# A change to a kernel

A Trainium2 kernel in raw Bass. Each change is traced through the code before it is run; then its result is given, and at the end why.

## The inputs

From the reference program:

~~~python
kernel_name = 'mk_vit_tower_postln_d1_tok_img768_r4_7d75a7'
~~~

The reference program's inputs, by name, type and shape:

~~~text
x: float32 [64, 3, 224, 224]
L0_tok_cls_token: float32 [1, 1, 192]
L0_tok_W: float32 [192, 6912]
L0_tok_b: float32 [192]
L0_attn_W_attn: float32 [192, 576]
L0_attn_b_attn: float32 [576]
L0_attn_W_proj: float32 [192, 192]
L0_attn_b_proj: float32 [192]
L0_ffn_ln1_g: float32 [192]
L0_ffn_ln1_b: float32 [192]
L0_ffn_qkv_w: float32 [576, 192]
L0_ffn_proj_w: float32 [192, 192]
L0_ffn_proj_b: float32 [192]
L0_ffn_ln2_g: float32 [192]
L0_ffn_ln2_b: float32 [192]
L0_ffn_gate_w: float32 [8, 192]
L0_ffn_gate_b: float32 [8]
L0_ffn_w1: float32 [8, 768, 192]
L0_ffn_b1: float32 [8, 768]
L0_ffn_w2: float32 [8, 192, 768]
L0_ffn_b2: float32 [8, 192]
~~~

## The kernel

This version passes the check below. Parts that the changes do not touch are left out, as marked.

~~~python
from contextlib import ExitStack
import numpy as np
import concourse.bass as bass
from concourse import mybir
F32 = mybir.dt.float32
I32 = mybir.dt.int32
ALU = mybir.AluOpType
ACT = mybir.ActivationFunctionType
AX_X = mybir.AxisListType.X
P = 128
BATCH, CHANNELS, SIDE = 64, 3, 224
IMGS = BATCH * CHANNELS
# ... lines 13 to 19 left out
DIM = 192
SEQ = BINS + 1
# ... lines 22 to 27 left out
TOKENS = BATCH * SEQ
HEADS, HEAD = 12, 16
KH = DIM // 2
# ... lines 31 to 34 left out
LANES = 4
LANE = P // LANES
# ... lines 37 to 123 left out
def at_least(eng, sem, n):
    if not (isinstance(n, int) and n <= 0):
        eng.wait_ge(sem, n)
# ... lines 127 to 157 left out
def spectrum(nc, ctx, sem, xh, table, dft_in, power, w_tok, wt, wt_in, load_constants):
# ... lines 159 to 187 left out
    def program_sync(sp):
# ... lines 189 to 200 left out
        all_but_one, last_row = slice(0, FREQ - 1), slice(FREQ - 1, FREQ)
# ... lines 202 to 254 left out
    def program_tensor(pe):
        pe.wait_ge(dft_in_s, 16)
        by_columns = lambda count: (slice(0, COL_GROUP), slice(COL_GROUP, count))
# ... lines 258 to 360 left out
def tokens_of_rings(nc, ctx, sem, rank_row, swaps, index_in, a, table, raw, wt, wt_in, x_all, spare, W, xT, spectrum_done, ring_done, store_ring):
# ... lines 362 to 390 left out
    turned, batch_set, batch_mm = sem("turned"), sem("batch_set"), sem("batch_mm")
# ... lines 392 to 453 left out
    def program_tensor(pe):
        pe.wait_ge(wt_in, 16 * CHANNELS)
        def turn(b, j):
# ... lines 457 to 467 left out
            last.then_inc(turned, 1)
# ... lines 469 to 502 left out
    def program_scalar(act):
        def batch_copies(b, j):
# ... lines 505 to 509 left out
            act.wait_ge(turned, b + 1)
# ... lines 511 to 603 left out
                                                in0=kept, scalar=swaps[:, 1, bass.ds(2 * n + half, 1)], in1=other,
                                                op0=ALU.mult, op1=ALU.add)
            last.then_inc(points_done, 1)
            if isinstance(n, int) and j == 1:
                add_cls()
            if isinstance(n, int) and j == CHUNKS - 1:
                add_positions()
            q, chunk = j // CHUNKS, j % CHUNKS
            if q >= 1 and chunk == FINISH_AT:
                finish(pair - 1, q - 1)
            for h in range(2):
                if chunk == K_AT + h:
                    batch_k(pair, h)
        by_pairs(dve, step)
        finish(PAIRS - 1, PAIRS - 1)
        for h in range(2):
            batch_k(PAIRS, h)
    def done(eng):
        eng.wait_ge(cls_stored, 16)
        eng.wait_ge(tok_stored, 32)
        eng.wait_ge(turned, PAIRS + 1)
    return program_sync, program_pool, program_tensor, program_scalar, program_vector, done, store_tokens
LOGIT_BANK = (2, 5, 6)
def busy_work(pe, W, bank, count):
    wide = bank.rearrange("p (r n) -> p r n", n=P)
    for _ in range(count):
        pe.matmul(wide, W["identity"], W["all_ones"][:, None, :].to_broadcast([P, 4, P]), start=True, stop=True)
class Chain:
    def __init__(self, eng, sem, per):
        self.eng, self.sem, self.per = eng, sem, per
    def begin(self, item):
        self.base, self.n = item * self.per, 0
    def did(self, ins):
        self.n += 1
        return ins.then_inc(self.sem, 1)
    def wait(self):
        self.eng.wait_ge(self.sem, self.base + self.n)
    def end(self):
        assert self.n == self.per, self.n
def attention_buffers(sb, space):
    sizes = [AUNITS // 2 * UI * DIM, 2 * 2 * DIM, 4 * 2 * HEADS * SEQ, 2 * LANES * P, 2 * 2 * DIM]
    at = [sum(sizes[:n]) for n in range(6)]
    v_half = lambda buf: buf.rearrange("p (u r g e) -> p u r g e", u=AUNITS // 2, g=2, r=LANES)
    return {
        "v_own": [v_half(space[0:HS, at[0]:at[1]]), v_half(sb("v_own", [HS, sizes[0]])[:])],
        "v": space[:, at[1]:at[2]].rearrange("p (r n) -> p r n", r=2),
        "s": space[:, at[2]:at[3]].rearrange("p (r h t) -> p r h t", r=4, t=SEQ),
        "pT": space[0:HS, at[3]:at[4]].rearrange("p (r n) -> p r n", r=2),
        "o": space[:, at[4]:at[5]].rearrange("p (r h d) -> p r h d", r=2, d=HEAD),
        "mx": sb("mx", [P, AUNITS, 2 * HEADS]),
        "rs": sb("rs", [P, AUNITS, 2 * HEADS]),
        "st": sb("st", [P, TT, 6]),
        "mv": sb("mv", [P, TT, 2]),
        "st_next": sb("st_next", [P, TT, 6]),
        "mv_next": sb("mv_next", [P, TT, 2]),
    }
def inverse_root(pool, W, var, sem, done_before):
    pool.tensor_scalar(var, var, EPS, None, ALU.add).then_inc(sem, 1)
    pool.wait_ge(sem, done_before + 1)
    pool.tensor_tensor(var, var, W["minus_half"][:, :, None].to_broadcast([P, var.shape[1], 1]), ALU.pow
                       ).then_inc(sem, 1)
def statistics(dve, c, x, st, mv, sem):
    for t in range(c * 3, c * 3 + 3):
        last = dve.bn_stats(st[:, t, :], x[:, t, :])
    last.then_inc(sem, 1)
    dve.wait_ge(sem, 2 * c + 1)
    for t in range(c * 3, c * 3 + 3):
        last = dve.bn_aggr(mv[:, t, :], st[:, t, :])
    last.then_inc(sem, 1)
def normalise(dve, c, x, mv, out, powed, sem):
    dve.wait_ge(powed, 2 * (c + 1))
    for t in range(c * 3, c * 3 + 3):
        last = dve.tensor_scalar(out[:, t, :], x[:, t, :], mv[:, t, 0:1], mv[:, t, 1:2], ALU.subtract, ALU.mult)
    last.then_inc(sem, 1)
def attention(sem, name, W, B, layer, raw, x_all, ready):
    S = lambda n: sem(f"{name}_{n}")
    psum = W["psum"]
    xT, q, k_own, v_own, v, s, mx, rs = W["xT"], W["q"], W["k_own"], B["v_own"], B["v"], B["s"], B["mx"], B["rs"]
    pT, o, st, mv = B["pT"], B["o"], B["st"], B["mv"]
    L1 = layer == 1
# ... lines 684 to 690 stand in the diff
        "x_tr", "xT", "qk_mm", "q_act", "k_dve", "k_act")]
    v_mm, v_out, own_mm, v_done = S("v_mm"), S("v_out"), S("own_mm"), S("v_done")
    t_tr, tT_done, twice = [S(n) if L1 else None for n in ("t_tr", "tT", "twice")]
    stat0, pow0 = [S(n) if not L1 else None for n in ("stat0", "pow0")]
    xin_done = W["xin_done"]
    sc_mm, maxed, less, exped, summed = S("sc"), S("maxed"), S("less"), S("exp"), S("sum")
    p_tr, pT_done, av, o_done, o_tr, oT_done = S("p_tr"), S("pT"), S("av"), S("o"), S("o_tr"), S("oT")
    proj, z_done, stat1, pow1, normed = S("proj"), S("z"), S("stat1"), S("pow1"), S("normed")
    lanes = xT[0:KH].rearrange("p h (b s) -> p h b s", s=LANE)
    def images_of(c):
        first, last = [min(BATCH, n * TC // SEQ) for n in (c, c + 1)]
        return first, BATCH if c == NC - 1 else last
    def lane_parts(c):
        at, end = c * TC, min((c + 1) * TC, TOKENS)
        parts = []
        while at < end:
            whole = (end - at) // SEQ if at % SEQ == 0 else 0
            n = whole * SEQ if whole else min(SEQ - at % SEQ, end - at)
            parts.append((at - c * TC, at // SEQ, max(whole, 1), at % SEQ, SEQ if whole else n))
            at += n
        return parts
    def qk_complete(eng):
        if L1:
            eng.wait_ge(q_act, NC * 2)
            eng.wait_ge(k_dve, NC)
            eng.wait_ge(k_act, NC)
        else:
            eng.wait_ge(W["q_out"], BINS // 2 + 1)
            eng.wait_ge(W["k_out"], 2 * (BINS // 2 + 1))
    def by_units(parts, tile_part=None):
        tiles = 0
        for t in range(G + 4):
            for lag, f in parts:
                if lag <= t < G + lag:
                    f(t - lag)
            if tile_part and t >= G + 1:
                while tiles < TT and (t == G + 3 or (output_units(tiles) <= t - 4 and (t > G + 1 or tiles < 4))):
                    tile_part(tiles)
                    tiles += 1
    def output_units(t):
        return min(G, -(-(t + 1) * P // UT))
    def image(u, g, r):
        return (u * 2 + g) * LANES + r
    def program_sync(sp):
        if not L1:
            ready(sp)
            for c in range(NC):
                full = min((c + 1) * 3, TOKENS // P)
                sp.dma_start(x_all[:, c * 3:full, :],
                             raw[c * TC:full * P, :].rearrange("(t p) e -> p t e", p=P)).then_inc(raw_in[c], 16)
            sp.dma_start(x_all[0:TAIL, TT - 1, :], raw[SHARE_T * P:TOKENS, :]).then_inc(raw_in[NC - 1], 16)
        else:
            sp.wait_ge(sc_mm, G)
            for e in range(EXPERTS):
                sp.dma_start(W["w1_buf"][:, e], W["w1"][:, e]).then_inc(W["w1_in"], 16)
    def program_pool(pool):
        pool.wait_ge(W["in"], W["in_n"])
        pool.wait_ge(W["fills_set"], 2)
        for c in range(NC if L1 else NC + 1):
            if c < NC:
                pool.wait_ge(stat1, 2 * (c + 1))
                inverse_root(pool, W, mv[:, c * 3:c * 3 + 3, 1:2], pow1, 2 * c)
            if not L1 and c >= 1:
                pool.wait_ge(stat0, 2 * c)
                inverse_root(pool, W, B["mv_next"][:, c * 3 - 3:c * 3, 1:2], pow0, 2 * (c - 1))
            if L1:
                pool.wait_ge(z_done, 3 * (c + 1))
                part = slice(c * 3, c * 3 + 3)
                pool.tensor_tensor(x_all[:, part, :], z[:, part, :], x_all[:, part, :], ALU.add).then_inc(twice, 1)
    def program_tensor(pe):
        pe.wait_ge(W["in"], W["in_n"])
        def x_transposes(c):
            pe.wait_ge(xin_done, c + 1)
            for h in range(2):
                at_least(pe, xT_done, 2 * c - 1 + h if c else 0)
                for i in range(3):
                    last = pe.transpose(psum[0:KH, X_BANK + h, i * P:(i + 1) * P], xin[:, c * 3 + i, h * KH:(h + 1) * KH],
                                        W["identity"])
                last.then_inc(x_tr, 1)
        def projections(c):
            pe.wait_ge(xT_done, 2 * (c + 1))
            first, last_img = images_of(c)
            n = (last_img - first) * SEQ
            for t in (2, 3, 0, 1):
                if c and t < 2:
                    pe.wait_ge(q_act, 2 * c - 1 + t)
                elif c:
                    pe.wait_ge(k_dve if t == 2 else k_act, c)
                for h in range(2):
                    last = pe.matmul(psum[0:KH, QK_BANK[t], 0:n].rearrange("p (b s) -> p b s", s=SEQ),
                                     W["wqk"][:, h, t * KH:(t + 1) * KH], lanes[:, h, first:last_img, 0:SEQ],
                                     start=(h == 0), stop=(h == 1))
                last.then_inc(qk_mm, 1)
        def project_v(u):
# ... lines 785 to 791 stand in the diff
                    first = image(u, g, 0) * LANE
                    last = pe.matmul(psum[:, V_BANK, g * DIM:(g + 1) * DIM], xT[0:rows, h, first:first + P],
                                     W["wv"][0:rows, h, :], start=(h == 0), stop=(h == 1))
            last.then_inc(v_mm, 1)
        def own_values(u):
            if L1 and u == 0:
                qk_complete(pe)
            pe.wait_ge(v_out, u + 1)
            at_least(pe, v_done, u)
            for r in range(LANES):
                lane = slice(r * LANE, r * LANE + SEQ)
                last = pe.matmul(psum[0:HS, OWN_BANK + r, 0:2 * DIM], W["spread"][lane, :], v[lane, u % 2, :],
                                 start=True, stop=True)
            last.then_inc(own_mm, 1)
        def scores(u):
            if L1 and u == 0:
                reach = image(u, 1, LANES - 1) * SEQ + LANE
                c = next(c for c in range(NC) if images_of(c)[1] * SEQ >= reach)
                pe.wait_ge(q_act, 2 * (c + 1))
                pe.wait_ge(k_dve, c + 1)
                pe.wait_ge(k_act, c + 1)
            at_least(pe, less, u)
            for g in range(2):
                for h in range(2):
                    for r in range(LANES):
                        first = image(u, g, r) * SEQ
                        last = pe.matmul(psum[r * LANE:(r + 1) * LANE, SCORE_BANK, (g * 2 + h) * HS:(g * 2 + h + 1) * HS],
                                         q[:, h, first:first + LANE], k_own[:, h, :, first:first + SEQ],
                                         start=True, stop=True)
            last.then_inc(sc_mm, 1)
# ... lines 822 to 827 stand in the diff
            last.then_inc(p_tr, 1)
        def values(u):
            pe.wait_ge(v_done, u + 1)
            pe.wait_ge(pT_done, u + 1)
            at_least(pe, o_done, u)
            for g in range(2):
                for h in range(2):
                    for r in range(LANES):
                        at = (g * 2 + h) * P + r * LANE
                        last = pe.matmul(psum[r * LANE:(r + 1) * LANE, VALUE_BANK, (g * 2 + h) * KH:(g * 2 + h + 1) * KH],
                                         pT[:, u % 2, at:at + LANE],
                                         v_own[u // (G // 2)][:, u % (G // 2), r, g, h * KH:(h + 1) * KH], start=True, stop=True)
# ... lines 840 to 846 stand in the diff
                                    o[:, u % 2, n * HPH:(n + 1) * HPH, :].rearrange("p h d -> p (h d)"), W["identity"])
            last.then_inc(o_tr, 1)
        def out_projection(t):
            if t == 0:
                pe.wait_ge(W["pads_set"], 17)
                pe.wait_ge(v_done, G)
            pe.wait_ge(oT_done, output_units(t))
            at_least(pe, z_done, t - 3)
            for h in range(2):
                last = pe.matmul(psum[:, OUT_BANK + t % 4, 0:DIM], xT[0:KH + h, h, t * P:(t + 1) * P],
                                 W["wp"][0:KH + h, h, :], start=(h == 0), stop=(h == 1))
            last.then_inc(proj, 1)
        def t_transposes(c):
            pe.wait_ge(normed, c + 1)
            at_least(pe, tT_done, 2 * c)
            for h in range(2):
                for i in range(3):
                    last = pe.transpose(psum[0:KH, h, i * P:(i + 1) * P],
                                        W["normed"][:, c * 3 + i, h * KH:(h + 1) * KH], W["identity"])
            last.then_inc(t_tr, 1)
        def router_logits(c):
            pe.wait_ge(tT_done, 2 * (c + 1))
            for t in range(c * 3, c * 3 + 3):
                for h in range(2):
                    last = pe.matmul(psum[:, LOGIT_BANK[c], t * EXPERTS:(t + 1) * EXPERTS], W["tT"][:, h, t * P:(t + 1) * P],
                                     W["gate"][:, h, :], start=(h == 0), stop=(h == 1))
            last.then_inc(W["logits_mm"], 1)
        if L1:
            x_transposes(0)
            x_transposes(1)
            projections(0)
            x_transposes(2)
            projections(1)
            projections(2)
# ... lines 881 to 887 stand in the diff
            pe.wait_ge(o_done, G)
            pe.wait_ge(pT_done, G)
            for c in range(NC + 1):
                if c < NC:
                    busy_work(pe, W, psum[:, VALUE_BANK + 1, :], (1, 2, 0)[c])
                    t_transposes(c)
                if c >= 1:
                    router_logits(c - 1)
        else:
            pe.wait_ge(less, G)
            busy_work(pe, W, psum[:, SCORE_BANK, :], 7)
    def program_scalar(act):
        act.wait_ge(W["in"], W["in_n"])
        def copy_xT(c):
            for h in range(2):
                act.wait_ge(x_tr, 2 * c + h + 1)
                for at, img, count, pos, n in lane_parts(c):
                    last = act.activation(lanes[:, h, img:img + count, pos:pos + n],
                                          psum[0:KH, X_BANK + h, at:at + count * n].rearrange("p (b s) -> p b s", s=n),
                                          ACT.Identity, scale=W["g1"][:, h:h + 1], bias=W["b1"][:, h:h + 1])
                last.then_inc(xT_done, 1)
        def copy_q(c):
            first, last_img = images_of(c)
            for t in range(2):
                act.wait_ge(qk_mm, c * 4 + t + 3)
                act.activation(q[:, t, first * SEQ:last_img * SEQ], psum[0:KH, QK_BANK[t], 0:(last_img - first) * SEQ], ACT.Copy
                               ).then_inc(q_act, 1)
        def place_last_heads(c):
            first, last_img = images_of(c)
            act.wait_ge(qk_mm, c * 4 + 2)
            for i in range(HPH):
                last = act.activation(k_own[:, 1, i, first * SEQ:last_img * SEQ],
                                      psum[0:KH, QK_BANK[3], 0:(last_img - first) * SEQ], ACT.Identity,
                                      scale=W["own"][:, i:i + 1])
            last.then_inc(k_act, 1)
        def copy_v(u):
            act.wait_ge(v_mm, u + 1)
            at_least(act, own_mm, u - 1)
            act.activation(v[:, u % 2, :], psum[:, V_BANK, 0:2 * DIM], ACT.Copy).then_inc(v_out, 1)
        def exponent(u):
            act.wait_ge(less, u + 1)
            act.activation(s[:, u % 4], s[:, u % 4], ACT.Exp, scale=SCALE).then_inc(exped, 1)
        def copy_pT(u):
            act.wait_ge(p_tr, u + 1)
            at_least(act, av, u - 1)
            act.activation(pT[:, u % 2, :], psum[0:HS, TURN_BANK, 0:LANES * P], ACT.Copy).then_inc(pT_done, 1)
        def copy_oT(u):
            act.wait_ge(o_tr, u + 1)
            turned = psum[0:KH, BACK_BANK, 0:LANES * P].rearrange("p (g h r t) -> p h g r t", g=2, h=2, r=LANES)
            for h in range(2):
                last = act.activation(
                    xT[0:KH, h, u * UT:(u + 1) * UT].rearrange("p (g r t) -> p g r t", g=2, r=LANES),
                    turned[:, h, :, :, 0:SEQ], ACT.Copy)
            last.then_inc(oT_done, 1)
        if L1:
            copy_xT(0)
            copy_xT(1)
            place_last_heads(0)
            copy_q(0)
            copy_xT(2)
            place_last_heads(1)
# ... lines 949 to 955 stand in the diff
                for h in range(2):
                    act.activation(W["tT"][:, h, c * TC:(c + 1) * TC], psum[0:KH, h, 0:TC], ACT.Identity,
                                   scale=W["g2"][:, h:h + 1], bias=W["b2"][:, h:h + 1]).then_inc(tT_done, 1)
                store_rows(act, c)
    def store_rows(act, c):
        act.wait_ge(normed, c + 1)
        full = min((c + 1) * 3, SHARE_T)
        for to, cols in ((slice(0, DIM), slice(0, DIM)), (slice(DIM, DIM + REST), slice(0, REST))):
            act.dma_start(W["rows_n"][c * TC:full * P, to].rearrange("(t p) e -> p t e", p=P),
                          W["normed"][:, c * 3:full, cols]).then_inc(W["rows_stored"], 16)
            if c == NC - 1:
                act.dma_start(W["rows_n"][SHARE_T * P:TOKENS, to], W["normed"][0:TAIL, SHARE_T, cols]
                              ).then_inc(W["rows_stored"], 16)
    def program_vector(dve):
        dve.wait_ge(W["in"], W["in_n"])
        def place_k(c):
            first, last_img = images_of(c)
            n = (last_img - first) * SEQ
            dve.wait_ge(qk_mm, c * 4 + 1)
            dve.tensor_tensor(k_own[:, 0, :, first * SEQ:last_img * SEQ],
                              psum[0:KH, QK_BANK[2], None, 0:n].to_broadcast([KH, HPH, n]),
                              W["own"][:, :, None].to_broadcast([KH, HPH, n]), ALU.mult).then_inc(k_dve, 1)
        if L1:
            for c in range(NC):
                place_k(c)
        marks = 1 if L1 else 2
        def mask_and_max(u):
            dve.wait_ge(sc_mm, u + 1)
            at_least(dve, p_tr, u - 3)
            scores = psum[:, SCORE_BANK, 0:2 * HEADS * SEQ].rearrange("p (h t) -> p h t", t=SEQ)
            if not L1:
                dve.tensor_tensor(s[:, u % 4], scores, W["causal"][:, None, :].to_broadcast([P, 2 * HEADS, SEQ]), ALU.add
                                  ).then_inc(maxed, 1)
                dve.wait_ge(maxed, marks * u + 1)
                scores = s[:, u % 4]
            dve.tensor_reduce(mx[:, u, :], scores, AX_X, ALU.max).then_inc(maxed, 1)
            dve.wait_ge(maxed, marks * (u + 1))
            dve.tensor_tensor(s[:, u % 4], scores, mx[:, u, :, None].to_broadcast([P, 2 * HEADS, SEQ]), ALU.subtract
                              ).then_inc(less, 1)
        def sums(u):
            dve.wait_ge(exped, u + 1)
            dve.tensor_reduce(rs[:, u, :], s[:, u % 4], AX_X, ALU.add).then_inc(summed, 1)
            dve.wait_ge(summed, 2 * u + 1)
            dve.reciprocal(rs[:, u, :], rs[:, u, :]).then_inc(summed, 1)
        def share_out(u):
            dve.wait_ge(av, u + 1)
            dve.wait_ge(summed, 2 * (u + 1))
            at_least(dve, o_tr, u - 1)
            dve.tensor_tensor(o[:, u % 2], psum[:, VALUE_BANK, 0:2 * DIM].rearrange("p (h d) -> p h d", d=HEAD),
                              rs[:, u, :, None].to_broadcast([P, 2 * HEADS, HEAD]), ALU.mult).then_inc(o_done, 1)
        def place_v(u):
            dve.wait_ge(own_mm, u + 1)
            for r in range(0, LANES, 2):
                last = dve.tensor_tensor(v_own[u // (G // 2)][:, u % (G // 2), r:r + 2],
                                         psum[0:HS, OWN_BANK + r:OWN_BANK + r + 2, 0:2 * DIM].rearrange(
# ... lines 1011 to 1017 stand in the diff
                    dve.wait_ge(raw_in[c], 32 if c == NC - 1 else 16)
                for t in range(c * 3, c * 3 + 3):
                    dve.wait_ge(proj, t + 1)
                    dve.tensor_tensor(z[:, t, :], psum[:, OUT_BANK + t % 4, 0:DIM], x_all[:, t, :], ALU.add
                                      ).then_inc(z_done, 1)
                dve.wait_ge(z_done, 3 * (c + 1))
                statistics(dve, c, z, st, mv, stat1)
            if 1 <= c <= NC:
                normalise(dve, c - 1, z, mv, W["normed"] if L1 else x_all, pow1, normed)
                if not L1:
                    dve.wait_ge(normed, c)
                    statistics(dve, c - 1, x_all, B["st_next"], B["mv_next"], stat0)
            if not L1 and c >= 2:
                normalise(dve, c - 2, x_all, B["mv_next"], W["normed"], pow0, xin_done)
        dve.wait_ge(normed, NC)
    def done(eng):
        eng.wait_ge(normed, NC)
        if L1:
            eng.wait_ge(tT_done, 2 * NC)
            eng.wait_ge(twice, NC)
    return program_sync, program_pool, program_tensor, program_scalar, program_vector, done
def experts(nc, ctx, sem, W, x_all, rows_n, sums, out, attention_done):
    sb = lambda n, shape, dt=F32: ctx.enter_context(nc.sbuf_tensor(f"moe_{n}", shape, dt))
    S = lambda n: sem(f"moe_{n}")
    w1, normed = W["w1_buf"], W["normed"]
    w2 = W["w2_buf"]
    rowin = sb("rowin", [P, 4, DIM + REST])
    rowT = sb("rowT", [P, 2, THIRDS, P])
    w1_now = sb("w1_now", [P, 2, W1_COLS])
    hT = W["z"].rearrange("p t e -> p (t e)")[:, 0:2 * HIDDEN].rearrange("p (r n) -> p r n", r=2)
    y = sb("y", [P, 4, DIM])
    logits = sb("logits", [P, TT, EXPERTS])
    top = sb("top", [P, TT, 8])
    topi = sb("topi", [P, TT, 8], mybir.dt.uint32)
    topf = sb("topf", [P, TT, TOPK])
    e21 = sb("e21", [P, TT])
    den = sb("den", [P, TT])
    share = sb("share", [P, TT, TOPK])
    pick = sb("pick", [P, TOPK, TT, EXPERTS])
    cw = sb("cw", [P, TT, EXPERTS])
    cwT = sb("cwT", [EXPERTS, TPAD])
    both = sb("both", [P, TT + 1, EXPERTS])
    earlier = sb("earlier", [P, 2, TT + 1, EXPERTS])
    count = sb("count", [P, EXPERTS])
    over = sb("over", [P, EXPERTS, TT])
    tiles = sb("tiles", [P, EXPERTS])
    upto = sb("upto", [P, EXPERTS, EXPERTS])
    end = sb("end", [P, EXPERTS])
    start = sb("start", [P, EXPERTS])
    place = sb("place", [P, TT, EXPERTS])
    picked = sb("picked", [P, TOPK, TT, EXPERTS])
    shared = sb("shared", [P, TOPK, TT, EXPERTS])
    slot_f = sb("slot_f", [P, TOPK, TT])
    slot = sb("slot", [P, TOPK, TT], I32)
    at_i = sb("at_i", [P, 2, TOPK * TT], I32)
    at_f = sb("at_f", [P, 2, TOPK * TT])
    at_lane = W["tT_all"].rearrange("p a n -> p (a n)").rearrange("p (n m) -> p n m", m=P)
    at_tile = sb("at_tile", [P, TOPK * TT, MT])
    sent = sb("sent", [P, TOPK * TT, 2, MT])
    unused = sb("unused", [P, MT])
    source = sb("source", [P, MT], I32)
    target = sb("target", [P, MT], I32)
    slot_share = sb("slot_share", [P, MT])
    past = sb("past", [1, MT, EXPERTS])
    tile_f = sb("tile_f", [1, MT])
    tile_expert = sb("tile_expert", [1, MT], I32)
    st = sb("st", [P, TT, 6])
    mv = sb("mv", [P, TT, 2])
    psum = W["psum"]
    w2_in, route_mm, route, e_done, counted, slot_done = (
        S("w2_in"), S("route_mm"), S("route"), S("e_done"), S("counted"), S("slot"))
    row_in, x_tr, rowT_done, w1_set, h_mm, g_done, y_mm, y_done = (
        [S(f"row_in{i}") for i in range(4)], S("x_tr"), S("rowT"), S("w1_set"), S("h_mm"), S("g_done"),
        S("y_mm"), S("y"))
    marked, found, rows_known, base_stored = S("marked"), S("found"), S("rows_known"), S("base_stored")
    added = [S(f"added{half}") for half in range(2)]
    other = W["tT_all"].rearrange("p a n -> p (a n)")[:, 0:TT * DIM].rearrange("p (t e) -> p t e", e=DIM)
    back_in = [S(f"back_in{c}") for c in range(NC)]
    cw_set, cw_tr, cwT_done, b2_mm, biased = S("cw_set"), S("cw_tr"), S("cwT"), S("b2_mm"), S("biased")
    stat, powed, final, out_done = S("stat"), S("pow"), S("final"), S("out")
    STORED = 16 * (2 * NC + 2)
    AHEAD = 5
    ROW_HALVES, ROW_BANKS, HIDDEN_BANK, Y_BANKS = (slice(0, REST), slice(REST, P)), (0, 1), 2, (6, 7)
# ... lines 1101 to 1117 left out
    def program_sync(sp):
# ... lines 1119 to 1122 left out
        def by_chunks(c):
            full = min((c + 1) * 3, SHARE_T)
            return slice(c * TC, full * P), slice(c * 3, full)
        sp.wait_ge(W["fills_set"], 1)
        sp.dma_start(sums[0][TOKENS:TOKENS + P, :], W["zeros"]).then_inc(base_stored, 16)
        rest = (TOKENS + P) % P
        sp.dma_start(sums[1][0:TOKENS + P - rest, :].rearrange("(t p) e -> p t e", p=P),
                     W["zeros"][:, None, :].to_broadcast([P, TT, DIM])).then_inc(base_stored, 16)
        sp.dma_start(sums[1][TOKENS + P - rest:TOKENS + P, :], W["zeros"][0:rest, :]).then_inc(base_stored, 16)
        for c in range(NC):
            sp.wait_ge(biased, 3 * (c + 1))
            rows, tiles_of = by_chunks(c)
            sp.dma_start(sums[0][rows, :].rearrange("(t p) e -> p t e", p=P), x_all[:, tiles_of, :]).then_inc(base_stored, 16)
        sp.dma_start(sums[0][SHARE_T * P:TOKENS, :], x_all[0:TAIL, SHARE_T, :]).then_inc(base_stored, 16)
        for half, to in enumerate((x_all, other)):
            sp.wait_ge(added[half], 16 * MT // 2)
            for c in range(NC):
                rows, tiles_of = by_chunks(c)
                sp.dma_start(to[:, tiles_of, :], sums[half][rows, :].rearrange("(t p) e -> p t e", p=P)
                             ).then_inc(back_in[c], 16)
            sp.dma_start(to[0:TAIL, SHARE_T, :], sums[half][SHARE_T * P:TOKENS, :]).then_inc(back_in[NC - 1], 16)
# ... lines 1144 to 1151 left out
    def program_pool(pool):
# ... lines 1153 to 1159 left out
        def add(i):
# ... lines 1161 to 1165 left out
            pool.indirect_dma_start(out=sums[i % 2], out_offset=bass.IndirectOffsetOnAxis(ap=target[:, i, None], axis=0),
# ... lines 1167 to 1183 left out
        last = pe.matmul(counts, W["all_ones"], earlier[:, (LEVELS - 1) % 2].rearrange("p t e -> p (t e)"),
                         start=False, stop=True)
# ... lines 1186 to 1265 left out
    def program_vector(dve):
        attention_done(dve)
        dve.wait_ge(W["in"], W["in_n"])
        def top_two(n):
            part = slice(n * 3, n * 3 + 3)
# ... lines 1271 to 1410 left out
        for c in range(NC + 1):
            if c < NC:
                dve.wait_ge(back_in[c], 64 if c == NC - 1 else 32)
                part = slice(c * 3, c * 3 + 3)
# ... lines 1415 to 1425 left out
def build(nc, a, out):
    dram = lambda name, rows, cols: nc.dram_tensor(name, (rows, cols), F32, kind="Internal").ap()
# ... lines 1428 to 1430 left out
    sums = [dram(f"result_rows{half}", TOKENS + P, DIM) for half in range(2)]
    with ExitStack() as ctx:
        sem = lambda name: ctx.enter_context(nc.semaphore(name))
# ... lines 1434 to 1487 left out
        psum = ctx.enter_context(nc.psum_tensor("psum", [P, 8, 512], F32))
# ... lines 1489 to 1511 left out
        moe_p = experts(nc, ctx, sem, moe, x_all, rows_n, sums, out, att1[-1])
# ... lines 1513 to 1599 left out
~~~

## The check

Each version is built for the chip and then run in the instruction-level simulator with its race detector on. The run must end, and the outputs must be finite and agree with the reference within bounds. A version can fail by a data race, a semaphore race, a deadlock, NaN or inf, wrong values, a read of memory that it has not written, or a refusal by the build. The simulator fills memory that was never written with NaN and refuses most reads of bytes that still belong to an earlier tile.

## Change 1, to the kernel above

~~~diff
--- before.py
+++ after.py
@@ -684,7 +684,7 @@
     xin = W["normed"] if L1 else x_all
     z = W["z"] if L1 else x_all
     G = AUNITS
-    SCORE_BANK, TURN_BANK, VALUE_BANK, V_BANK, BACK_BANK, OWN_BANK = 0, 1, 2, 3, 3, 4
+    SCORE_BANK, TURN_BANK, VALUE_BANK, V_BANK, BACK_BANK, OWN_BANK = 0, 1, 2, 3, 1, 4
     X_BANK, QK_BANK, OUT_BANK = 4, (6, 7, 1, 2), 4
     raw_in = [S(f"raw_in{c}") for c in range(NC)] if not L1 else None
     x_tr, xT_done, qk_mm, q_act, k_dve, k_act = [S(n) if L1 else None for n in (
@@ -785,7 +785,6 @@
             if L1:
                 pe.wait_ge(xT_done, 2 * min(NC, -(-(u + 1) * UT // TC)))
             at_least(pe, v_out, u)
-            at_least(pe, oT_done, u - 4)
             for g in range(2):
                 for h in range(2):
                     rows = KH if L1 else KH + h
@@ -822,6 +821,7 @@
         def p_transposes(u):
             pe.wait_ge(exped, u + 1)
             at_least(pe, pT_done, u)
+            at_least(pe, oT_done, u - 1)
             for n in range(LANES):
                 last = pe.transpose(psum[0:HS, TURN_BANK, n * P:(n + 1) * P],
                                     s[:, u % 4, n * HPH:(n + 1) * HPH, :].rearrange("p h t -> p (h t)"), W["identity"])
@@ -840,7 +840,7 @@
             last.then_inc(av, 1)
         def o_transposes(u):
             pe.wait_ge(o_done, u + 1)
-            pe.wait_ge(v_out, min(G, u + 5))
+            pe.wait_ge(pT_done, min(G, u + 2))
             at_least(pe, oT_done, u)
             for n in range(LANES):
                 last = pe.transpose(psum[0:KH, BACK_BANK, n * P:(n + 1) * P],
@@ -881,7 +881,7 @@
         else:
             pe.wait_ge(W["pads_set"], 17)
             qk_complete(pe)
-        by_units([(1, scores), (0, project_v), (1, own_values), (2, p_transposes), (3, values), (4, o_transposes)],
+        by_units([(1, scores), (3, values), (1, own_values), (4, o_transposes), (0, project_v), (2, p_transposes)],
                  out_projection)
         if L1:
             pe.wait_ge(less, G)
@@ -949,7 +949,7 @@
             copy_q(1)
             place_last_heads(2)
             copy_q(2)
-        by_units([(0, copy_v), (1, exponent), (2, copy_pT), (4, copy_oT)])
+        by_units([(4, copy_oT), (1, exponent), (0, copy_v), (2, copy_pT)])
         if L1:
             for c in range(NC):
                 act.wait_ge(t_tr, c + 1)
@@ -1011,7 +1011,7 @@
                                              "p r (g e) -> p r g e", g=2),
                                          W["own_v"][:, None, None, :].to_broadcast([HS, 2, 2, DIM]), ALU.mult)
             last.then_inc(v_done, 1)
-        by_units([(1, mask_and_max), (2, sums), (1, place_v), (3, share_out)])
+        by_units([(1, mask_and_max), (3, share_out), (2, sums), (1, place_v)])
         for c in range(NC + 1 if L1 else NC + 2):
             if c < NC:
                 if not L1:
~~~

### Trace

1. Hunks in order.
- BACK_BANK goes from 3 to 1, which is TURN_BANK; V_BANK 3 is now alone.
- `project_v` loses `at_least(pe, oT_done, u - 4)`.
- `p_transposes` gains `at_least(pe, oT_done, u - 1)`.
- `o_transposes` swaps `v_out >= min(G, u + 5)` for `pT_done >= min(G, u + 2)`.
- PE trip order becomes scores(t-1), values(t-3), own_values(t-1), o_transposes(t-4), project_v(t), p_transposes(t-2).
- ACT order: copy_oT(t-4), exponent(t-1), copy_v(t), copy_pT(t-2).
- DVE order: mask_and_max(t-1), share_out(t-3), sums(t-2), place_v(t-1).

2. Bank 1, p after o. Can `p_transposes(u)` overwrite data that `copy_oT` still reads? At t=u+2 the preceding back transpose on PE is o_transposes(u-2). The wait `oT_done >= u-1` means copy_oT(u-2) has finished. At t=4, u=2 needs 1, from copy_oT(0). At t=G+1, u=G-1 needs G-2, from copy_oT(G-3). Exact. copy_pT(u-1) is covered by `pT_done >= u`.

3. Bank 1, o after p. o_transposes(v) at t=v+4 follows p_transposes(v+1) from trip t-1. `pT_done >= v+2` means copy_pT(v+1) finished; for v=G-2 and G-1 the cap G covers copy_pT(G-1). `oT_done >= v` covers the earlier back copy. So PE never writes bank 1 while ACT reads it, which the Trainium skill names as a collision whatever the columns. The o transposes replace rows 0:KH, but p_transposes rewrites all 0:HS rows that copy_pT reads.

4. Bank 3 without the removed wait: `project_v(u)` keeps `at_least(pe, v_out, u)`, so copy_v(u-1) has read the bank. No back data remains there.

5. The dropped `v_out` wait also kept `copy_oT` off xT that project_v still reads. Is that order lost? project_v(v) reads columns from `image(u, g, 0) * LANE`, that is [256v, 256v+256). copy_oT(u) writes [u*UT, (u+1)*UT), and UT is 8*SEQ with SEQ at most LANE=32, so it ends at or below 256(u+1). Overlap needs v<=u. Before o_transposes(u) in trip u+4, own_values(u+3) waited `v_out >= u+4`; for the last units, own_values(G-1) waited G. All overlapping reads are complete before o_tr rises.

6. Deadlock, middle trip t on PE. scores needs less t-1 (DVE trip t-1). values needs v_done t-2, pT_done t-2, o_done t-3, all produced by trip t-1. own_values needs v_out t (copy_v(t-1), ACT trip t-1) and v_done t-1. o_transposes needs o_done t-3 and pT_done t-2, both from trip t-1. Only p_transposes depends on the same ACT trip: oT_done t-3 from copy_oT(t-4), first in ACT's trip and fed by o_transposes(t-4), already issued. ACT's exponent needs mask_and_max(t-1), fed by scores, first on PE. The chain is acyclic.

7. DVE: share_out(t-3) now precedes sums(t-2), but needs sums(t-3), done in trip t-1; `summed >= 2 * (u + 1)` is met. Its av comes from values, now early on PE. place_v needs own_mm t from trip t. First trips: at t=1, exponent(0) comes before copy_v(1); own_values(0) needs copy_v(0) only. No cycle.

8. Rings. s: mask_and_max waits p_tr u-3, and sums(u-4), in an earlier trip, waited `summed` after its read of s. v: copy_v waits own_mm u-1. pT: av u-1. o: o_tr u-1. Each reuse distance still has its wait.

9. Other tenants of bank 1. In L1, QK_BANK[2] is bank 1; own_values(0) calls `qk_complete` in trip 1, before p_transposes(0) in trip 2. After the loop, t_transposes writes banks 0 and 1, with printed waits o_done and pT_done only. Does copy_oT(G-1) still read? The last out_projection waits `oT_done >= output_units(TT-1)`, and tile TT-1 ends at or past the last token, so the minimum gives G. All tiles are issued by t=G+3, so PE already holds that wait, also before the next layer. busy_work on bank 3 follows v_out G.

10. Tail: out_projection(4) waits z_done 1. DVE first needs share_out(G-1), fed by values(G-1) in trip G+2, ahead of the tiles. o_transposes(G-1) does not feed it. This ends. `w1_buf` loads follow sc_mm G; scores stays first in the trip, so that point has not moved.

11. Forecast: a pass. The riskiest access is PE overwriting bank 1 between the two ACT copies, closed by `at_least(pe, oT_done, u - 1)` and `pe.wait_ge(pT_done, min(G, u + 2))`. Remaining doubt lies in left-out lines.

Verdict before the run: it passes the check (chance of passing: 91 in 100).

### Result

The version passed the check.

## Why change 1 passed

A near version failed with a data race:

~~~text
PsumBankConflict: PSUM bank conflict (core 0): DVE READ(psum) and the earlier PE WRITE(psum) both use PSUM bank 4, partitions 0-31, and nothing orders them: the earlier instruction is PE instruction #2783 and engine DVE is only synchronized with PE instructions through #2774.
Prior Instruction I-2769 :  PE Matmult wait:S[a0_o]>=1 out=[dt.float32@psum_set+2432:[[4096, 96], [1, 128]]] in=[dt.float32@c_identity_set:[[128, 128], [1, 128]], dt.float32@power_set+22624:[[24832, 128], [1, 96]]] start_tensor_calc=True stop_tensor_calc=True is_transpose=True tile_size=(128, 128) tile_position=(0, 0) 
[cut]
~~~

From that version to this one:

~~~diff
--- before.py
+++ after.py
@@ -685,6 +685,5 @@
     z = W["z"] if L1 else x_all
     G = AUNITS
-    SCORE_BANK, TURN_BANK, VALUE_BANK, V_BANK, OWN_BANK = 0, 1, 2, 3, 4
-    BACK = slice(2 * DIM, 2 * DIM + P)
+    SCORE_BANK, TURN_BANK, VALUE_BANK, V_BANK, BACK_BANK, OWN_BANK = 0, 1, 2, 3, 1, 4
     X_BANK, QK_BANK, OUT_BANK = 4, (6, 7, 1, 2), 4
     raw_in = [S(f"raw_in{c}") for c in range(NC)] if not L1 else None
@@ -823,4 +822,5 @@
             pe.wait_ge(exped, u + 1)
             at_least(pe, pT_done, u)
+            at_least(pe, oT_done, u - 1)
             for n in range(LANES):
                 last = pe.transpose(psum[0:HS, TURN_BANK, n * P:(n + 1) * P],
@@ -841,7 +841,8 @@
         def o_transposes(u):
             pe.wait_ge(o_done, u + 1)
+            pe.wait_ge(pT_done, min(G, u + 2))
             at_least(pe, oT_done, u)
             for n in range(LANES):
-                last = pe.transpose(psum[0:KH, OWN_BANK + n, BACK],
+                last = pe.transpose(psum[0:KH, BACK_BANK, n * P:(n + 1) * P],
                                     o[:, u % 2, n * HPH:(n + 1) * HPH, :].rearrange("p h d -> p (h d)"), W["identity"])
             last.then_inc(o_tr, 1)
@@ -881,5 +882,5 @@
             pe.wait_ge(W["pads_set"], 17)
             qk_complete(pe)
-        by_units([(1, scores), (3, values), (1, own_values), (0, project_v), (2, p_transposes), (4, o_transposes)],
+        by_units([(1, scores), (3, values), (1, own_values), (4, o_transposes), (0, project_v), (2, p_transposes)],
                  out_projection)
         if L1:
@@ -933,5 +934,5 @@
         def copy_oT(u):
             act.wait_ge(o_tr, u + 1)
-            turned = psum[0:KH, OWN_BANK:OWN_BANK + 4, BACK].rearrange("p (g h) (r t) -> p h g r t", g=2, r=LANES)
+            turned = psum[0:KH, BACK_BANK, 0:LANES * P].rearrange("p (g h r t) -> p h g r t", g=2, h=2, r=LANES)
             for h in range(2):
                 last = act.activation(
@@ -949,5 +950,5 @@
             place_last_heads(2)
             copy_q(2)
-        by_units([(0, copy_v), (1, exponent), (2, copy_pT), (4, copy_oT)])
+        by_units([(4, copy_oT), (1, exponent), (0, copy_v), (2, copy_pT)])
         if L1:
             for c in range(NC):
~~~

The riskiest place is bank 1, which now holds the p and back transposes in turn: PE writes it and ACT copies it out. The Trainium skill's PSUM page gives the rule: two engines must not access one bank and quadrant at once, whatever the columns.

`at_least(pe, oT_done, u - 1)` holds p_transposes(u) until copy_oT(u-2) has finished. `pe.wait_ge(pT_done, min(G, u + 2))` holds o_transposes(u) until copy_pT(u+1) has finished. With back before p in each PE trip, those are exactly the neighbouring copies. ACT issues copy_oT first, so the new wait closes no cycle.

The near version put back transposes in `psum[0:KH, OWN_BANK + n, BACK]`, spare columns of the own-values banks. The message's offset 2432 is 4*512 + 384: bank 4, column 2*DIM, and its `a0_o>=1` wait fits o_transposes(0). The DVE read is cut off, but is likely `place_v`, which waits on `own_mm` and so is not ordered after a later back transpose. Here `BACK_BANK` is 1. DVE's own use of bank 1, `place_k` in layer 1, ends before `qk_complete` lets PE pass.

The trace in hindsight. The forecast was right. Steps 2 and 3 decided it, with step 6 for deadlock: both directions of bank 1's reuse were counted correctly against the two new waits.

Step 9 is false where it says t_transposes has "printed waits o_done and pT_done only": `pe.wait_ge(less, G)` is printed too, and t_transposes itself waits `normed` at c + 1 and `tT_done` at 2 * c. Its conclusion stands, since the last out_projection waits `oT_done` at G.

Step 5 rests on SEQ being at most LANE = 32, and the line that sets BINS is left out. The pass settles the doubt over left-out lines for the simulator; a chip run is not run.

To carry over. When two PE products come to share a PSUM bank, check by unit number that each write waits for the other product's last copy, and that the copying engine's issue order does not turn that wait into a cycle; disjoint columns do not help.
